# A change to a kernel

A Trainium2 kernel in raw Bass. Each change is traced through the code before it is run; then its result is given, and at the end why.

## The inputs

From the reference program:

~~~python
kernel_name = 'mk_audio_tower_d1_tok_audfeat256_r4_84e5c6'
~~~

The reference program's inputs, by name, type and shape:

~~~text
x: float32 [32, 256, 64]
L0_tok_w: float32 [64]
L0_tok_b: float32 [1]
L0_attn_Wq: float32 [64, 64]
L0_attn_bq: float32 [64]
L0_attn_Wk: float32 [64, 64]
L0_attn_bk: float32 [64]
L0_attn_Wv: float32 [64, 64]
L0_attn_bv: float32 [64]
L0_attn_Wo: float32 [64, 64]
L0_attn_bo: float32 [64]
L0_ffn_gamma: float32 [64]
L0_ffn_beta: float32 [64]
L0_ffn_Wr: float32 [64, 8]
L0_ffn_br: float32 [8]
L0_ffn_W1: float32 [8, 64, 128]
L0_ffn_b1: float32 [8, 128]
L0_ffn_W2: float32 [8, 128, 64]
L0_ffn_b2: float32 [8, 64]
~~~

## The kernel

This version passes the check below. Parts that the changes do not touch are left out, as marked.

~~~python
import concourse.bass as bass
from concourse import mybir
from concourse.alu_op_type import AluOpType as ALU
from contextlib import ExitStack
def audio_tower_kernel(
    nc: bass.Bass,
    x: bass.AP,
    tok_w: bass.AP,
    tok_b: bass.AP,
    Wq: bass.AP,
    bq: bass.AP,
    Wk: bass.AP,
    bk: bass.AP,
    Wv: bass.AP,
    bv: bass.AP,
    Wo: bass.AP,
    bo: bass.AP,
    gamma: bass.AP,
    beta: bass.AP,
    Wr: bass.AP,
    br: bass.AP,
    W1: bass.AP,
# ... lines 23 to 26 left out
):
    fp32 = mybir.dt.float32
    bf16 = mybir.dt.bfloat16
    ACT = mybir.ActivationFunctionType
    AX = mybir.AxisListType
    B, N, D = x.shape
    S = out.shape[1]
    P = 128
    T = N // P
    R = 2
    Q = S // R
    NE, HID = W1.shape[0], W1.shape[2]
    UB = 4
    UNITS = B // UB
    TU = UB * T
    C = 2 * S
    G = 4
    MB = 3
    VX = D + 2
    SCALE = float(D) ** -0.5
    EPS = 1e-5
    STAT = 6
    x_rows = x.rearrange("b (p t) d -> p b (t d)", t=T)
    out_rows = out.rearrange("b (p r) d -> p b (r d)", r=R)
    mixd = nc.dram_tensor("mixd", (UNITS, 2 * NE, C), fp32).ap()
    scored = nc.dram_tensor("scored", (UNITS, UB * N), fp32).ap()
    rdend = nc.dram_tensor("rdend", (UNITS, 2 * G, Q), fp32).ap()
    rstd2d = nc.dram_tensor("rstd2d", (UNITS, 2 * G, Q), fp32).ap()
    ctx = ExitStack()
    with ctx:
        def sb(name, shape, dt=fp32):
            return ctx.enter_context(nc.sbuf_tensor(name, shape, dt))
        def sem(name):
            return ctx.enter_context(nc.semaphore(name))
# ... lines 61 to 68 left out
        w_bc = sb("w_bc", [P, D])
# ... lines 70 to 101 left out
        X = sb("X", [P, B, T * D])
# ... lines 103 to 107 left out
        one_plus = [sb(f"one_plus{i}", [P, TU]) for i in range(2)]
# ... lines 109 to 112 left out
        plus2 = sb("plus2", [P, TU])
        eps_g = sb("eps_g", [P, TU])
# ... lines 115 to 118 left out
        XZ = [sb(f"XZ{i}", [P, TU, D]) for i in range(2)]
# ... lines 120 to 123 left out
        H = sb("H", [P, UNITS, C])
# ... lines 125 to 129 left out
        E = [sb(f"E{i}", [Q, 2, R, S]) for i in range(2)]
# ... lines 131 to 136 left out
        ET = [sb(f"ET{i}", [Q, 2, R * S]) for i in range(2)]
        OT = sb("OT", [P, C])
# ... lines 139 to 163 left out
        PD = [ctx.enter_context(nc.psum_tensor(f"PD{i}", [P, 2, 512], fp32)) for i in range(4)]
# ... lines 165 to 181 left out
        def scratch(i):
            return PD[0][0:Q, 1, i * 64:(i + 1) * 64].rearrange("p (g e) -> p g e", e=NE)
# ... lines 184 to 191 left out
        wbc_in, bcol_in, w2_in = sem("wbc_in"), sem("bcol_in"), sem("w2_in")
# ... lines 193 to 199 left out
        expneg_ok, gate_ok, xg_ok, cmp_ok, pick_ok = sem("expneg_ok"), sem("gate_ok"), sem("xg_ok"), sem("cmp_ok"), sem("pick_ok")
        srow_in = [sem(f"srow_in{i}") for i in range(2)]
        hTp_ok, hT_ok = sem("hTp_ok"), sem("hT_ok")
        stat_ok, spread_ok, inv_ok, xz_ok, zp_ok, z_ok = (
            sem("stat_ok"), sem("spread_ok"), sem("inv_ok"), sem("xz_ok"), sem("zp_ok"), sem("z_ok"))
        SPREAD = 8
# ... lines 206 to 216 left out
        TOP = 17
# ... lines 218 to 222 left out
        K = UNITS * NE
        def unit(s, lag):
            return s - lag if 0 <= s - lag < UNITS else None
        def tile(u):
            return slice(u * UB, (u + 1) * UB)
        def cols(pr, qt=0, n=1):
            c0 = pr * S + qt * Q
            return slice(c0, c0 + n * Q)
        halves = [slice(p * D, (p + 1) * D) for p in range(2)]
        def load_x(queue, u):
            queue.dma_start(X[:, tile(u), :], x_rows[:, tile(u), :]).then_inc(x_in[u], 16)
        def load_x0(queue, half):
            bs = slice(half * UB // 2, (half + 1) * UB // 2)
            queue.dma_start(X[:, bs, :], x_rows[:, bs, :]).then_inc(x_in[0], 16)
        def read_mix(queue, n, half):
            queue.wait_ge(mixd_ok, 16 * (n + 1))
            if n >= MB:
                queue.wait_ge(ye_ok, NE * (n - MB + 1))
            e0, e1 = half * NE // 2, (half + 1) * NE // 2
            for i, p in enumerate(halves):
                queue.dma_start(mb[n % MB][p, e0:e1, :].rearrange("p e c -> p (e c)"),
                                mixd[n, i * NE + e0:i * NE + e1, :].rearrange("e c -> (e c)").partition_broadcast(D))\
                    .then_inc(mb_in[n % MB][half], 16)
        @block.sync
        def _(sp):
            load_x0(sp, 0)
            sp.dma_start(w_bc[:, :], tok_w.partition_broadcast(P)).then_inc(wbc_in, 16)
            load_x(sp, 1)
            sp.dma_start(wo_nat[:, :], Wo).then_inc(attn_in, 16)
            for p in halves:
                sp.dma_start(bq_raw[p, :], bq.unsqueeze(1)).then_inc(attn_in, 16)
                sp.dma_start(bk_col[p, :], bk.unsqueeze(1)).then_inc(attn_in, 16)
            sp.dma_start(bv_col[:, :], bv.unsqueeze(1)).then_inc(attn_in, 16)
            sp.dma_start(vbias[:, D:D + 1], bq[0:1].partition_broadcast(Q)).then_inc(attn_in, 16)
            sp.dma_start(vbias[:, D + 1:VX], bk[0:1].partition_broadcast(Q)).then_inc(attn_in, 16)
            def write_scores(u):
                sp.wait_ge(scoreT_ok, u)
                sp.dma_start(scored[u].rearrange("(g p) -> g p", p=P), scoreT[:, :]).then_inc(scored_ok, 16)
            def read_scores(u):
                sp.wait_ge(scored_ok, 16 * u)
                if u >= 3:
                    sp.wait_ge(cmp_ok, TU * (u - 1))
                sp.dma_start(srow[u % 2][:, :, :].rearrange("p b n -> p (b n)"), scored[u].partition_broadcast(P))\
                    .then_inc(srow_in[u % 2], 16)
            def spread(dst, line, done):
                for i, p in enumerate(halves):
                    sp.dma_start(dst[p, :], line[i * G:(i + 1) * G, :].rearrange("g q -> (g q)").partition_broadcast(D))\
                        .then_inc(done, 16)
            def write_den(u):
                sp.wait_ge(rdenT_ok, u + 1)
                sp.dma_start(rdend[u], rdenT[:, :]).then_inc(rdend_ok, 16)
            def read_den(u):
                sp.wait_ge(rdend_ok, 16 * (u + 1))
                if u >= 1:
                    sp.wait_ge(attn_ok, u)
                spread(rdbc, rdend[u], rd_in)
            def write_std2(u):
                sp.wait_ge(rstd2T_ok, u + 1)
                sp.dma_start(rstd2d[u], rstd2T[:, :]).then_inc(rstd2d_ok, 16)
            def read_std2(u):
                sp.wait_ge(rstd2d_ok, 16 * (u + 1))
                if u >= 1:
                    sp.wait_ge(u_ok, u)
                spread(rbc2, rstd2d[u], rb2_in)
            def write_mix(n):
                sp.wait_ge(mT_ok, n + 1)
                sp.dma_start(mixd[n], mT[:, :]).then_inc(mixd_ok, 16)
            def store(n):
                sp.wait_ge(y_ok, n + 1)
                sp.dma_start(out_rows[:, tile(n), :],
                             y[n % 4][:, :, :, :, :].rearrange("q a p r d -> q (a p) (r d)")).then_inc(stored[n % 4], 16)
# ... lines 294 to 306 left out
            for p in halves:
                sp.dma_start(gamma_col[p, :], gamma.unsqueeze(1)).then_inc(late_in, 16)
            sp.dma_start(br_bc[:, :], br.partition_broadcast(Q)).then_inc(late_in, 16)
            sp.dma_start(w2_sb[:, :, :], W2.rearrange("e h d -> h e d")).then_inc(w2_in, 16)
            for s in range(UNITS):
# ... lines 312 to 348 left out
            for pr, done in enumerate((y_ok, last_y_ok)):
                sp.wait_ge(done, UNITS if pr == 0 else 1)
                b0 = (UNITS - 1) * UB + 2 * pr
                sp.dma_start(out_rows[:, b0:b0 + 2, :],
# ... lines 353 to 356 left out
        def _(pool):
# ... lines 358 to 366 left out
            pool.iota(falling[:, :], pattern=[[-1, NE]], base=NE, channel_multiplier=0,
                      allow_small_or_imprecise_dtypes=True).then_inc(pool_prep, 1)
            pool.wait_ge(wbc_in, 16)
            def weigh(u):
                pool.wait_ge(x_in[u], 16)
                if u >= 2:
                    pool.wait_ge(sc_ok, 2 * (u - 2) + 1)
                pool.tensor_tensor(xw[u % 2][:, :, :], X[:, tile(u), :].rearrange("p b (t d) -> p (b t) d", d=D),
                                   w_bc[:, None, :].to_broadcast([P, TU, D]), ALU.mult).then_inc(xw_ok, 1)
            def apply_gate(u):
                pool.wait_ge(gate_ok, 2 * (u + 1))
                pool.wait_ge(xz_ok, u + 1)
                if u >= 1:
                    pool.wait_ge(xw_ok, u)
                x_u = X[:, tile(u), :].rearrange("p b (t d) -> p (b t) d", d=D)
                pool.tensor_tensor(x_u, x_u, gate[u % 2][:, :, None].to_broadcast([P, TU, D]), ALU.mult).then_inc(xg_ok, 1)
            def inverse_std(u):
                st, done = stat[u % 2], SPREAD * u
                pool.wait_ge(stat_ok, u + 1)
                pool.tensor_tensor(apart[:, :], st[:, :, 1], st[:, :, 4], ALU.subtract).then_inc(spread_ok, 1)
                pool.wait_ge(gate_ok, 2 * u + 1)
                pool.tensor_tensor(plus2[:, :], one_plus[u % 2][:, :], one_plus[u % 2][:, :], ALU.mult).then_inc(spread_ok, 1)
                pool.tensor_tensor(inner[:, :], st[:, :, 2], st[:, :, 5], ALU.add).then_inc(spread_ok, 1)
                pool.wait_ge(spread_ok, done + 1)
                pool.tensor_tensor(apart2[:, :], apart[:, :], apart[:, :], ALU.mult).then_inc(spread_ok, 1)
                pool.wait_ge(spread_ok, done + 2)
                pool.tensor_scalar(eps_g[:, :], plus2[:, :], 4.0 * EPS, None, ALU.mult).then_inc(spread_ok, 1)
                pool.wait_ge(spread_ok, done + 5)
                pool.tensor_tensor(outer[:, :], apart2[:, :], eps_g[:, :], ALU.add).then_inc(spread_ok, 1)
                pool.wait_ge(spread_ok, done + 6)
                pool.tensor_scalar(outer16[:, :], outer[:, :], 16.0, None, ALU.mult).then_inc(spread_ok, 1)
                pool.wait_ge(spread_ok, done + 7)
                pool.tensor_tensor(spread64[:, :], outer16[:, :], inner[:, :], ALU.add).then_inc(spread_ok, 1)
                pool.wait_ge(spread_ok, done + 8)
                if u >= 1:
                    pool.wait_ge(xz_ok, u)
                pool.tensor_tensor(inv[:, :], spread64[:, :], neg_half[:, :], ALU.pow).then_inc(inv_ok, 1)
            def normalise(u):
                pool.wait_ge(inv_ok, u + 1)
                if u >= 2:
                    pool.wait_ge(zp_ok, u - 1)
                x_u = X[:, tile(u), :].rearrange("p b (t d) -> p (b t) d", d=D)
                pool.tensor_tensor(XZ[u % 2][:, :, :], x_u, inv[:, :, None].to_broadcast([P, TU, D]), ALU.mult).then_inc(xz_ok, 1)
            def inverse_std2(u):
                pool.wait_ge(veps2_ok, u + 1)
                if u >= 1:
                    pool.wait_ge(rstd2Tp_ok, u)
                pool.tensor_tensor(rstd2[:, :], veps2[:, :], neg_half[0:Q, :], ALU.pow).then_inc(rstd2_ok, 1)
            def scale_out(u):
                pool.wait_ge(OT_ok, u + 1)
                pool.wait_ge(rd_in, 32 * (u + 1))
                if u >= 1:
                    pool.wait_ge(h1_ok, u)
                pool.tensor_tensor(attn[:, :], OT[:, :], rdbc[:, :], ALU.mult).then_inc(attn_ok, 1)
            def gather(k):
                n, e = divmod(k, NE)
                pool.wait_ge(ye_ok, k + 1)
                if e == 0:
                    pool.wait_ge(h1_ok, n + 1)
                    if n >= 4:
                        pool.wait_ge(backp_ok, n - 3)
                else:
                    pool.wait_ge(acc_ok, k)
                pool.tensor_tensor(acc[n % 4][:, :], H[:, n, :] if e == 0 else acc[n % 4][:, :], ye[k % 4][:, :], ALU.add)\
                    .then_inc(acc_ok, 1)
# ... lines 432 to 465 left out
        def _(act):
            load_x0(act, 1)
            act.dma_start(b_col[:, :], tok_b.partition_broadcast(P)).then_inc(bcol_in, 16)
            act.dma_start(wq_nat[:, :, :], Wq.unsqueeze(1).to_broadcast([D, 2, D])).then_inc(w_in, 16)
            act.dma_start(wk_nat[:, :, :], Wk.unsqueeze(1).to_broadcast([D, 2, D])).then_inc(w_in, 16)
            act.dma_start(wv_nat[:, :, :], Wv.unsqueeze(1).to_broadcast([D, 2, D])).then_inc(w_in, 16)
            load_x(act, 2)
            def centre_weights():
                act.wait_ge(w_in, 48)
                for i, w in enumerate((wq_nat, wk_nat, wv_nat)):
                    if i >= 1:
                        act.wait_ge(flat_ok, i)
                    act.activation(flat[:, :], w[:, 0, :], ACT.Copy, scale=-1.0 / D,
                                   accum_out=neg_mean[:, i:i + 1]).then_inc(flat_ok, 1)
                for i, w in enumerate((wq_nat, wk_nat, wv_nat)):
                    act.wait_ge(flat_ok, i + 1)
                    act.activation(w_cen[i][:, :, :], w[:, :, :], ACT.Identity, bias=neg_mean[:, i:i + 1]).then_inc(cen_ok, 1)
            def prepare_attn():
                act.wait_ge(pe_prep, 1)
                act.wait_ge(dve_prep, 2)
                act.activation(woT[:, :], woT_ps, ACT.Copy).then_inc(act_prep, 1)
                for i, p in enumerate(halves):
                    act.activation(wq_bd[p, p], wqT_ps[p, :], ACT.Copy)
                    act.activation(wk_bd[p, p], wkT_ps[p, :], ACT.Copy)
                    act.activation(wv_bd[p, i, D:D + 1], wqT_ps[p, 0:1], ACT.Copy)
                    act.activation(wv_bd[p, i, D + 1:VX], wkT_ps[p, 0:1], ACT.Copy)
                act.wait_ge(pe_prep, 2)
                for i, p in enumerate(halves):
                    act.activation(wv_bd[p, i, 0:D], wv_ps[p, :], ACT.Copy)
                act.activation(vbias[:, 0:D], bv_ps, ACT.Copy).then_inc(act_prep, 1)
                act.activation(bq_col[:, :], bq_raw[:, :], ACT.Copy, scale=SCALE).then_inc(act_prep, 1)
            def prepare_ffn():
                act.wait_ge(w1_in, 16 * N_W1)
                act.wait_ge(late_in, 16 * N_LATE)
                act.activation(w1_g[:, :, :], w1_raw[:, :, :], ACT.Identity, scale=gamma_col[:, 0:1]).then_inc(act_prep, 1)
            def exp_neg(u):
                act.wait_ge(sc_ok, 2 * u + 2)
                if u >= 1:
                    act.wait_ge(gate_ok, 2 * u)
                act.activation(expneg[:, :], score[u % 3][:, :], ACT.Exp, scale=-1.0).then_inc(expneg_ok, 1)
            def copy_scoreT(u):
                act.wait_ge(scoreTp_ok, u)
                if u >= 2:
                    act.wait_ge(scored_ok, 16 * (u - 1))
                act.activation(scoreT[:, :], scoreT_ps, ACT.Copy).then_inc(scoreT_ok, 1)
            def copy_denT(u):
                act.wait_ge(rdenTp_ok, u + 1)
                if u >= 1:
                    act.wait_ge(rdend_ok, 16 * u)
                act.activation(rdenT[:, :], rdenT_ps[u], ACT.Copy).then_inc(rdenT_ok, 1)
            def copy_std2T(u):
                act.wait_ge(rstd2Tp_ok, u + 1)
                if u >= 1:
                    act.wait_ge(rstd2d_ok, 16 * u)
                act.activation(rstd2T[:, :], rstd2T_ps[u], ACT.Copy).then_inc(rstd2T_ok, 1)
            def copy_hT(u):
                act.wait_ge(hTp_ok, u + 1)
                if u == 0:
                    act.wait_ge(bo_in, 32)
                act.activation(H[:, u, :], hT_ps, ACT.Identity, bias=bo_col[:, 0:1]).then_inc(hT_ok, 1)
            def copy_z(u):
                act.wait_ge(zp_ok, u + 1)
                if u >= 2:
                    act.wait_ge(vp_ok, u - 1)
                act.activation(zT[u % 2][:, :], z_ps, ACT.Copy, scale=float(D) ** 0.5).then_inc(z_ok, 1)
            def copy_q(u):
                act.wait_ge(qkp_ok, u + 1)
                if u >= 1:
                    act.wait_ge(S_ok, 2 * u)
                act.activation(qT[:, :, :], qk_ps[:, :, 0:S], ACT.Identity, bias=bq_col[:, 0:1], scale=SCALE).then_inc(q_ok, 1)
            def copy_k(u):
                act.activation(kT[:, :, :], qk_ps[:, :, S:2 * S], ACT.Identity, bias=bk_col[:, 0:1]).then_inc(k_ok, 1)
            def softmax(u, pr, ps=range(2)):
                if u >= 1:
                    act.wait_ge(ETp_ok, 2 * (u - 1) + pr + 1)
                if u >= 2 and pr == 0:
                    act.wait_ge(rd_step, 3 * (u - 2) + 1)
                for p in ps:
                    act.wait_ge(max_ok, 4 * u + 2 * pr + p + 1)
                    for qt in range(R):
                        last = act.activation(E[pr][:, p, qt, :], S_ps[pr][:, p, qt * S:(qt + 1) * S], ACT.Exp,
                                              bias=nmax[pr][:, p * R + qt:p * R + qt + 1], scale=1.0,
                                              accum_out=den[u % 2][:, p, pr, qt:qt + 1])
                    if p == 1:
                        last.then_inc(exp_ok, 1)
            def copy_ET(u, pr):
                act.wait_ge(ETp_ok, 2 * u + pr + 1)
                if u >= 1:
                    act.wait_ge(OTp_ok, 2 * (u - 1) + pr + 1)
                act.activation(ET[pr][:, :, :], ET_ps, ACT.Copy).then_inc(ET_ok, 1)
            def copy_OT(u):
                act.wait_ge(OTp_ok, 2 * (u + 1))
                if u == UNITS - 1:
                    act.wait_ge(rdenTp_ok, u + 1)
                if u >= 1:
                    act.wait_ge(attn_ok, u)
                act.activation(OT[:, :], OT_ps, ACT.Copy).then_inc(OT_ok, 1)
            def squares2(u):
                act.wait_ge(c2p_ok, u + 1)
                if u >= 1:
                    act.wait_ge(var2p_ok, u)
                act.activation(sq2[:, :], c2_ps[u], ACT.Square, scale=((1.0 + EPS) / D) ** 0.5).then_inc(sq2_ok, 1)
            def gap_tanh(n):
                act.wait_ge(top, TOP * n + 13)
                act.activation(tanh[:, :], gap[:, :], ACT.Tanh, scale=0.5).then_inc(tanh_ok, 1)
            def copy_mT(n):
                act.wait_ge(mTp_ok, n + 1)
                if n >= 1:
                    act.wait_ge(mixd_ok, 16 * n)
                act.activation(mT[:, :], mT_ps, ACT.Copy, scale=0.5).then_inc(mT_ok, 1)
            def gelu(k):
                e = k % NE
                act.wait_ge(hidp_ok, k + 1)
                if k >= 4:
                    act.wait_ge(yp_ok, k - 3)
                act.activation(hid[k % 4][:, :, :], hid_ps[k % 2][:, :, 0:C], ACT.Gelu,
                               bias=b1_eff[:, e:e + 1]).then_inc(hid_ok, 1)
            def copy_y(n):
                act.wait_ge(backp_ok, n + 1)
                if n >= 4:
                    act.wait_ge(stored[n % 4], 16 * (n // 4))
                for pr in range(2):
                    last = act.activation(y[n % 4][:, pr, :, :, :].rearrange("q p r d -> q r p d"),
                                          back_ps.rearrange("q (a r p d) -> q a r p d", a=2, r=R, p=2)[:, pr],
                                          ACT.Copy)
                last.then_inc(y_ok, 1)
            def copy_last_y():
                act.wait_ge(backp_ok, UNITS)
                act.wait_ge(stored[3], 16 * (UNITS // 4 - 1))
                act.activation(y[3][:, 0, :, :, :].rearrange("q p r d -> q r p d"),
                               last_ps[0].rearrange("q (r p d) -> q r p d", r=R, p=2), ACT.Copy).then_inc(y_ok, 1)
            exp_neg(0)
            centre_weights()
            copy_scoreT(1)
            exp_neg(1)
            prepare_attn()
            load_x(act, 3)
            for s in range(UNITS):
                if (u := unit(s, 1)) is not None:
                    copy_ET(u, 0)
                copy_z(s)
                if (u := unit(s, -2)) is not None:
                    copy_scoreT(u)
                if (u := unit(s, 3)) is not None:
                    copy_std2T(u)
                if (u := unit(s, 1)) is not None:
                    copy_ET(u, 1)
                copy_hT(s)
                if (u := unit(s, -2)) is not None:
                    exp_neg(u)
                if (u := unit(s, -4)) is not None:
                    load_x(act, u)
                if (u := unit(s, 1)) is not None:
                    copy_denT(u)
                copy_q(s)
                copy_k(s)
                if s == UNITS - 1:
                    gap_tanh(0)
                if (u := unit(s, 2)) is not None:
                    squares2(u)
                if s == UNITS - 1:
                    copy_mT(0)
                softmax(s, 0)
                softmax(s, 1, [0])
                if (u := unit(s, 1)) is not None:
                    copy_OT(u)
                softmax(s, 1, [1])
                if s == 1:
                    prepare_ffn()
            act.wait_ge(dve_prep, 7)
            act.activation(warm[:, :], b1_eff[:, 0:1], ACT.Gelu)
            copy_ET(UNITS - 1, 1)
            for k in range(K):
                gelu(k)
                if k == 0:
                    copy_std2T(UNITS - 3)
                    gap_tanh(1)
                if k == 1:
                    copy_denT(UNITS - 1)
# ... lines 645 to 671 left out
        def _(pe):
            def prepare_attn():
                pe.wait_ge(attn_in, 16 * N_ATTN)
                pe.wait_ge(cen_ok, 3)
                pe.transpose(wqT_ps, w_cen[0][:, :, :].rearrange("o c d -> o (c d)"), ident[0:D, 0:D])
                pe.transpose(wkT_ps, w_cen[1][:, :, :].rearrange("o c d -> o (c d)"), ident[0:D, 0:D])
                pe.transpose(woT_ps, wo_nat[:, :], ident[0:D, 0:D]).then_inc(pe_prep, 1)
                pe.wait_ge(act_prep, 1)
                pe.matmul(wv_ps, w_cen[2][:, :, :].rearrange("o c d -> o (c d)"), woT[:, :], start=True, stop=True)
                pe.matmul(bv_ps, bv_col[:, 0:1].to_broadcast([D, Q]), woT[:, :], start=True, stop=True)\
                    .then_inc(pe_prep, 1)
            def expert_bias(e0, e1):
                pe.wait_ge(ffn_in, 16 * N_FFN)
                pe.wait_ge(w1_in, 16 * N_W1)
                for e in range(e0, e1):
                    pe.matmul(w1b_ps[:, e:e + 1], w1_raw[0:D, e, :], beta_col[:, :], start=True, stop=True)
            def prepare_ffn():
                pe.matmul(wrb_ps, beta_col[:, 0:1].to_broadcast([D, Q]), wr_raw[0:D, :], start=True, stop=True)
                pe.transpose(b1_ps, b1_nat[:, :], ident[0:NE, 0:NE])
                pe.transpose(b2_ps, b2_nat[:, :], ident[0:NE, 0:NE]).then_inc(pe_prep, 1)
            def spread_score0():
                pe.wait_ge(sc_ok, 2)
                for g in range(TU):
                    last = pe.transpose(line0_ps[:, g // 4, (g % 4) * P:(g % 4 + 1) * P],
                                        score[0][:, g:g + 1].to_broadcast([P, P]), ident[:, :])
                    if g % 4 == 3:
                        last.then_inc(line0_ok, 1)
            def turn_score(u):
                pe.wait_ge(sc_ok, 2 * u + 2)
                if u >= 2:
                    pe.wait_ge(scoreT_ok, u - 1)
                if u >= 3:
                    pe.wait_ge(exp_ok, 2 * (u - 2))
                pe.transpose(scoreT_ps, score[u % 3][:, :], ident[:, :]).then_inc(scoreTp_ok, 1)
            def select_z(u, pr):
                pe.wait_ge(pick_ok, 2 * u + pr + 1)
                pe.wait_ge(xz_ok, u + 1)
                if u >= 2:
                    pe.wait_ge(OT_ok, u - 1)
                for t in range(T):
                    for p in range(2):
                        g = (2 * pr + p) * T + t
                        last = pe.matmul(z_ps[halves[p], cols(pr, 0, R)], XZ[u % 2][:, g, :], pick[u % 2][:, g, :],
                                         start=(t == 0), stop=(t == T - 1))
                if pr == 1:
                    last.then_inc(zp_ok, 1)
            def select(u, pr):
                pe.wait_ge(xg_ok, u + 1)
                pe.wait_ge(z_ok, u + 1)
                for t in range(T):
                    for p in range(2):
                        b = 2 * pr + p
                        last = pe.matmul(hT_ps[halves[p], cols(pr, 0, R)], X[:, u * UB + b, t * D:(t + 1) * D],
                                         pick[u % 2][:, b * T + t, :], start=(t == 0), stop=(t == T - 1))
                if pr == 1:
                    last.then_inc(hTp_ok, 1)
            def turn_den(u):
                pe.wait_ge(rd_step, 3 * (u + 1))
                if 3 <= u < UNITS - 1:
                    pe.wait_ge(u_ok, u - 2)
                pe.transpose(rdenT_ps[u], rden_qk[:, :], ident[0:Q, 0:Q]).then_inc(rdenTp_ok, 1)
            def turn_std2(u):
                pe.wait_ge(rstd2_ok, u + 1)
                pe.transpose(rstd2T_ps[u], rstd2[:, :], ident[0:Q, 0:Q]).then_inc(rstd2Tp_ok, 1)
            def project(u):
                if u == 0:
                    pe.wait_ge(act_prep, 3)
                else:
                    pe.wait_ge(ET_ok, 2 * u)
                for i, w in enumerate((wq_bd, wk_bd)):
                    for pr in range(2):
                        for p in range(2):
                            last = pe.matmul(qk_ps[halves[p ^ pr], pr, i * S:(i + 1) * S], w[halves[p], halves[p]],
                                             zT[u % 2][halves[p], cols(pr, 0, R)], start=True, stop=True)
                last.then_inc(qkp_ok, 1)
            def values(u):
                pe.wait_ge(scoreT_ok, min(u + 2, UNITS - 1))
                if u >= 1:
                    pe.wait_ge(exp_ok, 2 * u)
                for pr in range(2):
                    for qt in range(R):
                        last = pe.matmul(v_ps[:, pr, qt * 2 * VX:(qt + 1) * 2 * VX], zT[u % 2][:, cols(pr, qt)],
                                         wv_bd[:, :, :].rearrange("p a c -> p (a c)"), start=True, stop=True)
                last.then_inc(vp_ok, 1)
            def scores(u, pr):
                pe.wait_ge(q_ok, u + 1)
                pe.wait_ge(k_ok, u + 1)
                if pr == 1:
                    pe.wait_ge(v_ok, 2 * (u + 1))
                for qt in range(R):
                    for p in range(2):
                        last = pe.matmul(S_ps[pr][:, p, qt * S:(qt + 1) * S], qT[halves[p ^ pr], pr, qt * Q:(qt + 1) * Q],
                                         kT[halves[p ^ pr], pr, :], start=True, stop=True)
                last.then_inc(S_ok, 1)
            def turn_exp(u, pr):
                pe.wait_ge(exp_ok, 2 * u + pr + 1)
                pe.wait_ge(k_ok, u + 1)
                if pr == 1:
                    pe.wait_ge(ET_ok, 2 * u + 1)
                for p in range(2):
                    for kt in range(R):
                        for qt in range(R):
                            last = pe.transpose(ET_ps[:, p, kt * S + qt * Q:kt * S + (qt + 1) * Q],
                                                E[pr][:, p, qt, kt * Q:(kt + 1) * Q], ident[0:Q, 0:Q])
                last.then_inc(ETp_ok, 1)
            def attend(u, pr):
                pe.wait_ge(ET_ok, 2 * u + pr + 1)
                pe.wait_ge(v_ok, 2 * (u + 1))
                if pr == 0:
                    pe.wait_ge(hT_ok, min(u + 2, UNITS))
                for kt in range(R):
                    for p in range(2):
                        last = pe.matmul(OT_ps[halves[p], cols(pr, 0, R)], v[u % 2][:, pr, kt, p, 0:D],
                                         ET[pr][:, p, kt * S:(kt + 1) * S], start=(kt == 0), stop=(kt == R - 1))
                last.then_inc(OTp_ok, 1)
            def centre2(u):
                pe.wait_ge(h1_ok, u + 1)
                if u <= 1:
                    pe.wait_ge(dve_prep, 7)
                else:
                    pe.wait_ge(u_ok, u - 1 if u < UNITS - 2 else u)
                if u + 1 < UNITS - 1:
                    pe.wait_ge(rdenT_ok, u + 2)
                pe.matmul(c2_ps[u], center[:, :], H[:, u, :], start=True, stop=True).then_inc(c2p_ok, 1)
            def variance2(u):
                pe.wait_ge(sq2_ok, u + 1)
                for g in range(G):
                    last = pe.matmul(var2_ps[u].rearrange("q (p g) -> q p g", g=G)[:, :, g], sq2[:, g * Q:(g + 1) * Q], ones2[:, :],
                                     start=True, stop=True)
                last.then_inc(var2p_ok, 1)
            def logits(n):
                pe.wait_ge(u_ok, n + 1)
                if n == 0:
                    pe.wait_ge(dve_prep, 8)
                else:
                    pe.wait_ge(mT_ok, n)
                for g in range(G):
                    last = pe.matmul(lg_ps[:, 2 * g:2 * g + 2, :], uT[:, n, g * Q:(g + 1) * Q],
                                     wr_bd[:, :, :].rearrange("p a e -> p (a e)"), start=True, stop=True)
                last.then_inc(lgp_ok, 1)
            def turn_mix(n):
                pe.wait_ge(top, TOP * (n + 1))
                for g in range(G):
                    last = pe.transpose(mT_ps[:, g * Q:(g + 1) * Q],
                                        mix[:, 2 * g:2 * g + 2, :].rearrange("q a e -> q (a e)"), ident[0:Q, 0:Q])
                last.then_inc(mTp_ok, 1)
# ... lines 818 to 845 left out
                last.then_inc(yp_ok, 1)
            def turn_back(n):
                pe.wait_ge(acc_ok, NE * (n + 1))
                if n == 0:
                    pe.wait_ge(u_ok, UNITS)
                else:
                    pe.wait_ge(y_ok, n)
                for g in range(G):
                    last = pe.transpose(back_ps[:, g * P:(g + 1) * P], acc[n % 4][:, g * Q:(g + 1) * Q], ident[:, :])
                last.then_inc(backp_ok, 1)
            pe.wait_ge(pool_prep, 4)
            spread_score0()
            turn_score(1)
            prepare_attn()
            for s in range(UNITS):
                select_z(s, 0)
                select_z(s, 1)
                if (u := unit(s, -2)) is not None:
                    turn_score(u)
                if s == UNITS - 1:
                    logits(0)
                if (u := unit(s, 3)) is not None:
                    turn_std2(u)
                if (u := unit(s, 1)) is not None:
                    turn_exp(u, 1)
                select(s, 0)
                select(s, 1)
                if (u := unit(s, 1)) is not None:
                    turn_den(u)
                project(s)
                if (u := unit(s, 2)) is not None:
                    centre2(u)
                values(s)
                scores(s, 0)
                if (u := unit(s, 1)) is not None:
                    attend(u, 0)
                scores(s, 1)
                if s == UNITS - 1:
                    turn_mix(0)
                if (u := unit(s, 1)) is not None:
                    attend(u, 1)
                if (u := unit(s, 2)) is not None:
                    variance2(u)
                if s == 1:
                    pe.wait_ge(rdenT_ok, 1)
                    expert_bias(0, NE)
                    prepare_ffn()
                turn_exp(s, 0)
            logits(1)
            turn_exp(UNITS - 1, 1)
            hidden(0)
            attend(UNITS - 1, 0)
            hidden(1)
            attend(UNITS - 1, 1)
            turn_den(UNITS - 1)
            turn_std2(UNITS - 3)
            for k in range(2, K, 2):
# ... lines 903 to 906 left out
                if k == 2:
                    turn_mix(1)
                if k == 6:
                    centre2(UNITS - 2)
# ... lines 911 to 937 left out
        def _(dve):
# ... lines 939 to 947 left out
            def weigh0():
                dve.wait_ge(x_in[0], 32)
                dve.wait_ge(wbc_in, 16)
                dve.tensor_tensor(xw[0][:, :, :], X[:, tile(0), :].rearrange("p b (t d) -> p (b t) d", d=D),
                                  w_bc[:, None, :].to_broadcast([P, TU, D]), ALU.mult).then_inc(xw0_ok, 1)
            def score_sum(u):
                if u == 0:
                    dve.wait_ge(xw0_ok, 1)
                else:
                    dve.wait_ge(xw_ok, u)
                    dve.wait_ge(sc_ok, 2 * u)
                dve.tensor_reduce(ssum[:, :], xw[u % 2][:, :, :], AX.X, ALU.add).then_inc(sc_ok, 1)
                dve.wait_ge(sc_ok, 2 * u + 1)
                if u >= 3:
                    if u >= 4:
                        dve.wait_ge(scoreTp_ok, u - 3)
                    dve.wait_ge(expneg_ok, u - 2)
                    dve.wait_ge(cmp_ok, TU * (u - 2))
                dve.tensor_tensor(score[u % 3][:, :], ssum[:, :], b_col[:, 0:1].to_broadcast([P, TU]), ALU.add).then_inc(sc_ok, 1)
            def gate_value(u):
                dve.wait_ge(expneg_ok, u + 1)
                if u >= 2:
                    dve.wait_ge(spread_ok, SPREAD * (u - 1))
                dve.tensor_scalar(one_plus[u % 2][:, :], expneg[:, :], 1.0, None, ALU.add).then_inc(gate_ok, 1)
                dve.wait_ge(gate_ok, 2 * u + 1)
                if u >= 2:
                    dve.wait_ge(xg_ok, u - 1)
                dve.reciprocal(gate[u % 2][:, :], one_plus[u % 2][:, :]).then_inc(gate_ok, 1)
            tie_sb = tie[:, :, :].rearrange("p a b -> p (a b)")
            def compare(u, pr):
# ... lines 978 to 990 left out
            def one_hot(u, prs=(0, 1)):
                dve.wait_ge(cmp_ok, TU * u + 4 * (prs[-1] + 1))
                if u >= 2:
                    dve.wait_ge(hTp_ok, u - 1)
                gs, n = slice(4 * prs[0], 4 * (prs[-1] + 1)), 4 * len(prs)
                dve.tensor_tensor(pick[u % 2][:, gs, :], row_no[:, None, :].to_broadcast([P, n, S]),
                                  rank_ps[u % 2][:, gs, None].to_broadcast([P, n, S]), ALU.is_equal)\
                    .then_inc(pick_ok, len(prs))
            def statistics(u):
                dve.wait_ge(x_in[u], 32 if u == 0 else 16)
                if u >= 2:
                    dve.wait_ge(spread_ok, SPREAD * (u - 1))
                for g in range(TU):
                    b, t = divmod(g, T)
                    last = dve.bn_stats(stat[u % 2][:, g, :], X[:, u * UB + b, t * D:(t + 1) * D])
                last.then_inc(stat_ok, 1)
            def copy_v(u):
                dve.wait_ge(vp_ok, u + 1)
                if u >= 2:
                    dve.wait_ge(OTp_ok, 2 * (u - 1))
                    dve.wait_ge(rd_step, 3 * (u - 1))
                for pr in range(2):
                    dve.tensor_tensor(v[u % 2][:, pr, :, :, :].rearrange("q r p c -> q (r p) c"),
                                      v_ps[:, pr, :].rearrange("q (g c) -> q g c", c=VX),
                                      vbias[:, None, :].to_broadcast([Q, 2 * R, VX]), ALU.add).then_inc(v_ok, 1)
            def row_max(u, pr):
                dve.wait_ge(S_ok, 2 * u + pr + 1)
                if u >= 1:
                    dve.wait_ge(exp_ok, 2 * (u - 1) + pr + 1)
                for p in range(2):
                    dve.tensor_reduce(nmax[pr][:, p * R:(p + 1) * R], S_ps[pr][:, p, :].rearrange("q (r s) -> q r s", r=R),
                                      AX.X, ALU.max, negate=True).then_inc(max_ok, 1)
            def one_over_den(u):
                vu = v[u % 2][:, :, :, :, :].rearrange("q a r p c -> q p (a r) c")
                by_p = [a[:, :].rearrange("q (p g) -> q p g", g=G) for a in (rden, rden_q, rden_qk)]
                dve.wait_ge(exp_ok, 2 * (u + 1))
                dve.reciprocal(rden[:, :], den[u % 2][:, :, :, :].rearrange("q p a r -> q (p a r)")).then_inc(rd_step, 1)
                dve.wait_ge(rd_step, 3 * u + 1)
                dve.wait_ge(v_ok, 2 * (u + 1))
                dve.scalar_tensor_tensor(out=by_p[1], in0=vu[:, :, :, D], scalar=0.0, in1=by_p[0],
                                         op0=ALU.not_equal, op1=ALU.mult).then_inc(rd_step, 1)
                dve.wait_ge(rd_step, 3 * u + 2)
                if u >= 1:
                    dve.wait_ge(rdenTp_ok, u)
                dve.scalar_tensor_tensor(out=by_p[2], in0=vu[:, :, :, D + 1], scalar=0.0, in1=by_p[1],
                                         op0=ALU.not_equal, op1=ALU.mult).then_inc(rd_step, 1)
            def residual(u):
                dve.wait_ge(attn_ok, u + 1)
                dve.tensor_tensor(H[:, u, :], H[:, u, :], attn[:, :], ALU.add).then_inc(h1_ok, 1)
            def var_eps2(u):
                dve.wait_ge(var2p_ok, u + 1)
                if u >= 1:
                    dve.wait_ge(rstd2_ok, u)
                dve.tensor_scalar(veps2[:, :], var2_ps[u], EPS * EPS, None, ALU.add).then_inc(veps2_ok, 1)
            def normalise2(u):
                dve.wait_ge(rb2_in, 32 * (u + 1))
                dve.tensor_tensor(uT[:, u, :], c2_ps[u], rbc2[:, :], ALU.mult).then_inc(u_ok, 1)
            def prepare_router():
                dve.wait_ge(ffn_in, 16 * N_FFN)
                dve.wait_ge(late_in, 16 * N_LATE)
                for i, p in enumerate(halves):
                    dve.tensor_scalar(wr_bd[p, i, :], wr_raw[p, :], gamma_col[p, 0:1], None, ALU.mult)
            def prepare_ffn():
                dve.wait_ge(pe_prep, 3)
                dve.wait_ge(late_in, 16 * N_LATE)
                dve.tensor_copy(b1_T[:, :], b1_ps).then_inc(dve_prep, 1)
                dve.tensor_copy(b2_col[:, :], b2_ps)
                dve.wait_ge(dve_prep, 6)
                dve.tensor_tensor(br_eff[:, :], wrb_ps, br_bc[:, :], ALU.add)
                dve.tensor_tensor(b1_eff[:, :], w1b_ps, b1_T[:, :], ALU.add).then_inc(dve_prep, 1)
            def copy_ET0(u):
                dve.wait_ge(ETp_ok, 2 * u + 1)
                dve.wait_ge(OTp_ok, 2 * (u - 1) + 1)
                dve.tensor_copy(ET[0][:, :, :], ET_ps).then_inc(ET_ok, 1)
            def bc(a):
                return a[:, :, None].to_broadcast([Q, 2 * G, NE])
            def route(n, part):
                done = TOP * n
                if part == 0:
                    dve.wait_ge(lgp_ok, n + 1)
                    dve.tensor_tensor(lg[:, :, :], lg_ps, br_eff[:, None, :].to_broadcast([Q, 2 * G, NE]), ALU.add)\
                        .then_inc(top, 1)
                    dve.wait_ge(top, done + 1)
                    dve.tensor_reduce(top1_s, lg[:, :, :], AX.X, ALU.max).then_inc(top, 1)
                    dve.wait_ge(top, done + 2)
                    dve.tensor_tensor(is1[:, :, :], lg[:, :, :], bc(top1_s), ALU.is_equal).then_inc(top, 1)
                    dve.wait_ge(top, done + 3)
                    dve.tensor_tensor(pr1[:, :, :], is1[:, :, :], fall_s[:, None, :].to_broadcast([Q, 2 * G, NE]), ALU.mult)\
                        .then_inc(top, 1)
                if part == 1:
                    dve.wait_ge(top, done + 4)
                    dve.tensor_reduce(pm1_s, pr1[:, :, :], AX.X, ALU.max).then_inc(top, 1)
                    dve.wait_ge(top, done + 5)
                    dve.tensor_tensor(sel1_s, pr1[:, :, :], bc(pm1_s), ALU.is_equal).then_inc(top, 1)
                    dve.wait_ge(top, done + 6)
                    dve.scalar_tensor_tensor(out=lg2_s, in0=sel1_s, scalar=-3e38, in1=lg[:, :, :],
                                             op0=ALU.mult, op1=ALU.add).then_inc(top, 1)
                    dve.wait_ge(top, done + 7)
                    dve.tensor_reduce(top2[:, :], lg2_s, AX.X, ALU.max).then_inc(top, 1)
                if part == 2:
                    dve.wait_ge(top, done + 8)
                    dve.tensor_tensor(is2[:, :, :], lg2_s, bc(top2[:, :]), ALU.is_equal).then_inc(top, 1)
                    dve.tensor_tensor(gap[:, :], top1_s, top2[:, :], ALU.subtract).then_inc(top, 1)
                    dve.wait_ge(top, done + 9)
                    dve.tensor_tensor(pr2[:, :, :], is2[:, :, :], fall_s[:, None, :].to_broadcast([Q, 2 * G, NE]), ALU.mult)\
                        .then_inc(top, 1)
                    dve.wait_ge(top, done + 11)
                    dve.tensor_reduce(pm2_s, pr2[:, :, :], AX.X, ALU.max).then_inc(top, 1)
                    dve.wait_ge(top, done + 12)
                    dve.tensor_tensor(sel2[:, :, :], pr2[:, :, :], bc(pm2_s), ALU.is_equal).then_inc(top, 1)
                if part == 3:
                    dve.wait_ge(top, done + 13)
                    dve.tensor_tensor(both_s, sel1_s, sel2[:, :, :], ALU.add).then_inc(top, 1)
                    dve.tensor_tensor(diff_s, sel1_s, sel2[:, :, :], ALU.subtract).then_inc(top, 1)
                    dve.wait_ge(top, done + 15)
                    dve.wait_ge(tanh_ok, n + 1)
                    dve.tensor_tensor(lean[:, :, :], diff_s, bc(tanh[:, :]), ALU.mult).then_inc(top, 1)
                    dve.wait_ge(top, done + 16)
                    if n >= 1:
                        dve.wait_ge(mTp_ok, n)
                    dve.tensor_tensor(mix[:, :, :], both_s, lean[:, :, :], ALU.add).then_inc(top, 1)
            def weighted(k):
                n, e = divmod(k, NE)
                dve.wait_ge(yp_ok, k + 1)
                if e % (NE // 2) == 0:
                    dve.wait_ge(mb_in[n % MB][e // (NE // 2)], 32 * (n // MB + 1))
                if k >= 4:
                    dve.wait_ge(acc_ok, k - 3)
                dve.scalar_tensor_tensor(out=ye[k % 4][:, :], in0=y_ps[k % 2], scalar=b2_col[:, e:e + 1],
                                         in1=mb[n % MB][:, e, :], op0=ALU.add, op1=ALU.mult).then_inc(ye_ok, 1)
            dve.wait_ge(pool_prep, 2)
            dve.tensor_copy(tie_ps, tie[:, :, :].rearrange("p a b -> p (a b)")).then_inc(dve_prep, 1)
            dve.wait_ge(dve_prep, 2)
            dve.memset(block_mean[halves[0], halves[0]], 1.0 / D)
            dve.memset(block_mean[halves[1], halves[1]], 1.0 / D)
            dve.memset(ones2[halves[0], 0:1], 1.0)
            dve.memset(ones2[halves[1], 1:2], 1.0).then_inc(dve_prep, 1)
            dve.wait_ge(pool_prep, 4)
            dve.wait_ge(dve_prep, 4)
            dve.tensor_tensor(center[:, :], ident[:, :], block_mean[:, :], ALU.subtract).then_inc(dve_prep, 1)
            weigh0()
            dve.wait_ge(bcol_in, 16)
            score_sum(0)
            statistics(0)
            score_sum(1)
            gate_value(0)
            for pr in range(2):
                compare(0, pr)
                one_hot(0, [pr])
            score_sum(2)
            gate_value(1)
            statistics(1)
            for s in range(UNITS):
                if s == 2:
                    prepare_ffn()
                    prepare_router()
                if (u := unit(s, 2)) is not None:
                    residual(u)
                if s == UNITS - 1:
                    route(0, 0)
                if (u := unit(s, 1)) is not None:
                    one_over_den(u)
                if (u := unit(s, -1)) is not None:
                    compare(u, 0)
                    compare(u, 1)
                    one_hot(u)
                if s == UNITS - 2:
                    dve.wait_ge(pick_ok, 2 * UNITS)
                    dve.tensor_copy(fall_s, falling[:, :]).then_inc(dve_prep, 1)
                    dve.wait_ge(dve_prep, 8)
                if s == UNITS - 1:
                    route(0, 1)
                    route(0, 2)
                    route(0, 3)
                copy_v(s)
                row_max(s, 0)
# ... lines 1167 to 1173 left out
                if (u := unit(s, -2)) is not None:
                    gate_value(u)
                    statistics(u)
            copy_ET0(UNITS - 1)
            route(1, 0)
# ... lines 1179 to 1212 left out
_INS = ['x', 'L0_tok_w', 'L0_tok_b', 'L0_attn_Wq', 'L0_attn_bq', 'L0_attn_Wk', 'L0_attn_bk', 'L0_attn_Wv',
        'L0_attn_bv', 'L0_attn_Wo', 'L0_attn_bo', 'L0_ffn_gamma', 'L0_ffn_beta', 'L0_ffn_Wr', 'L0_ffn_br',
        'L0_ffn_W1', 'L0_ffn_b1', 'L0_ffn_W2', 'L0_ffn_b2']
KEPT = 0.8
def kernel(**inputs):
# ... lines 1218 to 1223 left out
    for name in _INS:
        a = _np.ascontiguousarray(inputs[name])
        arrays[f"in_{name}"] = a
        args.append(nc.dram_tensor(f"in_{name}", a.shape, _mybir.dt.from_np(a.dtype), kind="ExternalInput").ap())
    b, n, d = inputs['x'].shape
    args.append(nc.dram_tensor("out_0", (b, max(1, int(n * KEPT)), d), _mybir.dt.float32, kind="ExternalOutput").ap())
# ... lines 1230 to 1233 left out
~~~

## The check

Each version is built for the chip and then run in the instruction-level simulator with its race detector on. The run must end, and the outputs must be finite and agree with the reference within bounds. A version can fail by a data race, a semaphore race, a deadlock, NaN or inf, wrong values, a read of memory that it has not written, or a refusal by the build. The simulator fills memory that was never written with NaN and refuses most reads of bytes that still belong to an earlier tile.

## Change 1, to the kernel above

~~~diff
--- before.py
+++ after.py
@@ -245,8 +245,8 @@
                     .then_inc(mb_in[n % MB][half], 16)
         @block.sync
         def _(sp):
+            sp.dma_start(w_bc[:, :], tok_w.partition_broadcast(P)).then_inc(wbc_in, 16)
             load_x0(sp, 0)
-            sp.dma_start(w_bc[:, :], tok_w.partition_broadcast(P)).then_inc(wbc_in, 16)
             load_x(sp, 1)
             sp.dma_start(wo_nat[:, :], Wo).then_inc(attn_in, 16)
             for p in halves:
@@ -384,13 +384,13 @@
                 st, done = stat[u % 2], SPREAD * u
                 pool.wait_ge(stat_ok, u + 1)
                 pool.tensor_tensor(apart[:, :], st[:, :, 1], st[:, :, 4], ALU.subtract).then_inc(spread_ok, 1)
-                pool.wait_ge(gate_ok, 2 * u + 1)
-                pool.tensor_tensor(plus2[:, :], one_plus[u % 2][:, :], one_plus[u % 2][:, :], ALU.mult).then_inc(spread_ok, 1)
                 pool.tensor_tensor(inner[:, :], st[:, :, 2], st[:, :, 5], ALU.add).then_inc(spread_ok, 1)
                 pool.wait_ge(spread_ok, done + 1)
                 pool.tensor_tensor(apart2[:, :], apart[:, :], apart[:, :], ALU.mult).then_inc(spread_ok, 1)
-                pool.wait_ge(spread_ok, done + 2)
-                pool.tensor_scalar(eps_g[:, :], plus2[:, :], 4.0 * EPS, None, ALU.mult).then_inc(spread_ok, 1)
+                pool.wait_ge(gate_ok, 2 * u + 1)
+                pool.tensor_tensor(plus2[:, :], one_plus[u % 2][:, :], one_plus[u % 2][:, :], ALU.mult).then_inc(spread_ok, 1)
+                pool.wait_ge(spread_ok, done + 4)
+                pool.tensor_scalar(eps_g[:, :], plus2[:, :], 4.0 * EPS, 1e30, ALU.mult, ALU.min).then_inc(spread_ok, 1)
                 pool.wait_ge(spread_ok, done + 5)
                 pool.tensor_tensor(outer[:, :], apart2[:, :], eps_g[:, :], ALU.add).then_inc(spread_ok, 1)
                 pool.wait_ge(spread_ok, done + 6)
@@ -610,21 +610,24 @@
                     copy_std2T(u)
                 if (u := unit(s, 1)) is not None:
                     copy_ET(u, 1)
-                copy_hT(s)
+                if s >= 1:
+                    copy_hT(s)
                 if (u := unit(s, -2)) is not None:
                     exp_neg(u)
                 if (u := unit(s, -4)) is not None:
                     load_x(act, u)
                 if (u := unit(s, 1)) is not None:
                     copy_denT(u)
+                if s == UNITS - 1:
+                    gap_tanh(0)
                 copy_q(s)
                 copy_k(s)
-                if s == UNITS - 1:
-                    gap_tanh(0)
                 if (u := unit(s, 2)) is not None:
                     squares2(u)
                 if s == UNITS - 1:
                     copy_mT(0)
+                if s == 0:
+                    copy_hT(s)
                 softmax(s, 0)
                 softmax(s, 1, [0])
                 if (u := unit(s, 1)) is not None:
@@ -706,6 +709,8 @@
             def select_z(u, pr):
                 pe.wait_ge(pick_ok, 2 * u + pr + 1)
                 pe.wait_ge(xz_ok, u + 1)
+                if u == 1:
+                    pe.wait_ge(hT_ok, u)
                 if u >= 2:
                     pe.wait_ge(OT_ok, u - 1)
                 for t in range(T):
@@ -734,6 +739,7 @@
                 pe.wait_ge(rstd2_ok, u + 1)
                 pe.transpose(rstd2T_ps[u], rstd2[:, :], ident[0:Q, 0:Q]).then_inc(rstd2Tp_ok, 1)
             def project(u):
+                pe.wait_ge(z_ok, u + 1)
                 if u == 0:
                     pe.wait_ge(act_prep, 3)
                 else:
@@ -858,30 +864,34 @@
             turn_score(1)
             prepare_attn()
             for s in range(UNITS):
+                if s == UNITS - 1:
+                    logits(0)
                 select_z(s, 0)
                 select_z(s, 1)
                 if (u := unit(s, -2)) is not None:
                     turn_score(u)
-                if s == UNITS - 1:
-                    logits(0)
                 if (u := unit(s, 3)) is not None:
                     turn_std2(u)
                 if (u := unit(s, 1)) is not None:
                     turn_exp(u, 1)
-                select(s, 0)
-                select(s, 1)
+                if s >= 1:
+                    select(s, 0)
+                    select(s, 1)
                 if (u := unit(s, 1)) is not None:
                     turn_den(u)
                 project(s)
                 if (u := unit(s, 2)) is not None:
                     centre2(u)
+                if s == UNITS - 1:
+                    turn_mix(0)
                 values(s)
                 scores(s, 0)
+                if s == 0:
+                    select(s, 0)
+                    select(s, 1)
                 if (u := unit(s, 1)) is not None:
                     attend(u, 0)
                 scores(s, 1)
-                if s == UNITS - 1:
-                    turn_mix(0)
                 if (u := unit(s, 1)) is not None:
                     attend(u, 1)
                 if (u := unit(s, 2)) is not None:
@@ -1128,10 +1138,10 @@
             dve.wait_ge(pool_prep, 4)
             dve.wait_ge(dve_prep, 4)
             dve.tensor_tensor(center[:, :], ident[:, :], block_mean[:, :], ALU.subtract).then_inc(dve_prep, 1)
+            statistics(0)
             weigh0()
             dve.wait_ge(bcol_in, 16)
             score_sum(0)
-            statistics(0)
             score_sum(1)
             gate_value(0)
             for pr in range(2):
@@ -1144,10 +1154,10 @@
                 if s == 2:
                     prepare_ffn()
                     prepare_router()
+                if s == UNITS - 1:
+                    route(0, 0)
                 if (u := unit(s, 2)) is not None:
                     residual(u)
-                if s == UNITS - 1:
-                    route(0, 0)
                 if (u := unit(s, 1)) is not None:
                     one_over_den(u)
                 if (u := unit(s, -1)) is not None:
~~~

### Trace

1. The hunks, in diff order.
 - SP queue: the `w_bc` load (`wbc_in`) goes ahead of `load_x0(sp, 0)` (`x_in[0]`).
 - Pool `inverse_std`: `plus2` moves behind `inner` and `apart2`. The wait before `eps_g` goes from `done + 2` to `done + 4`, and `eps_g` gains a second op, `min` with 1e30.
 - ACT: `copy_hT(0)` moves behind `copy_k(0)`. `gap_tanh(0)` moves ahead of `copy_q` at the last s.
 - PE `select_z`: new wait `hT_ok >= 1` for u == 1. `project`: new wait `z_ok >= u + 1`.
 - PE loop: `logits(0)` goes ahead of `select_z`, `select(0, *)` behind `scores(0, 0)`, and `turn_mix(0)` ahead of `values`.
 - DVE: `statistics(0)` goes ahead of `weigh0`, and `route(0, 0)` ahead of `residual`.

2. SP order. `w_bc` is guarded by `wbc_in` 16 in `weigh0` and on Pool. `x_in[0]` still gets 16 from SP and 16 from ACT, and both DVE readers wait for 32. The counts do not depend on which load lands first. Closed.

3. `inverse_std` counts. The increments for one unit are now apart 1, inner 2, apart2 3, plus2 4, eps_g 5, outer 6, outer16 7, spread64 8, so SPREAD = 8 still holds. At u = 0, `apart2` waits 1 (apart), `eps_g` waits 4 (plus2 is the fourth), `outer` waits 5 (which covers apart2 and eps_g), and `spread64` waits 7 with inner at 2. At u = 1, done = 8 and the same offsets apply. Every increment comes from Pool, whose queue the Trainium skill describes as strict FIFO per core. Completion counts when all eight cores are done, so these counts name the intended producers.
 WAR: `inner`(u) overwrites what spread64(u-1) read. The wait for `done + 8` at unit u-1 precedes it. `one_plus[u % 2]` is rewritten by DVE only after `SPREAD * (u - 1)`, so the later read of it is still covered.

4. The new `min`. Can the clamp alter a value? `plus2` is (1 + exp(-score))², and 4·EPS times that reaches 1e30 only when exp(-score) is near 1.6e17. At that point the value dominates the variance and the gated row is close to nothing. Ordinary scores never reach it. All operands are fp32 in SBUF, which Pool may access, and two-op tensor_scalar is an ordinary form. Closed.

5. Can `plus2` placed later stall Pool? It waits `gate_ok >= 2u + 1`, from `gate_value(u)`. At u = 0 DVE runs `statistics(0)`, `weigh0`, `score_sum(0)`, `score_sum(1)`, `gate_value(0)`, and none of these waits on `spread_ok`. At u = 2 `gate_value(2)` waits `spread_ok >= 8`, which is unit 0's total. There is no cycle.

6. PE s = 0 with `select(0)` late. The order is select_z(0), turn_score(2), project(0), values(0), scores(0,0), select(0), scores(0,1). `project` reads `zT[0]`; the `z_ok` wait used to arrive through `select`, and is now `pe.wait_ge(z_ok, u + 1)`. The pool_prep 4 and act_prep 3 waits still stand for the weights. `scores(0,0)` needs q_ok 1 and k_ok 1. ACT runs copy_z(0), copy_scoreT(2), exp_neg(2), load_x(4), copy_q(0), copy_k(0), then copy_hT(0), so q and k come before the wait on `hTp_ok`. Does exp_neg(2) stall? It needs sc_ok 6 (score_sum(2), before the DVE loop) and gate_ok 4 (gate_value(1), likewise). `values(0)` needs scoreT_ok 2, from copy_scoreT(2), issued earlier. `select(0)` needs xg_ok 1, from Pool's `apply_gate(0)`, whose waits are gate_ok 2 and xz_ok 1. Pool's call order is left out, but neither count depends on `select(0)` or `copy_hT(0)`.

7. Readers of the hT bank. `select` waits on z_ok and `attend` on hT_ok, which points to z, hT and OT sharing space. Does select_z(1) overwrite hT before copy_hT(0) reads it? Formerly q_ok 1 implied that copy had been done; now it does not. The added `if u == 1: pe.wait_ge(hT_ok, u)` replaces it. For u = 2, OT_ok 1 follows attend(0), which waited hT_ok 2. At s = 1 copy_hT(1) keeps its old place before copy_q.
 H[:, 0, :] is next touched by `residual(0)` after attn_ok 1, which follows OT_ok 1 and hence hT_ok 2. `pick[0]` is rewritten by one_hot(2) after hTp_ok 1. All ordered.

8. The last s, call it L = UNITS-1, for deadlock. `logits(0)` waits u_ok 1 and dve_prep 8, the latter incremented at s = L-1 on DVE. PE has by then ended s = L-1, none of whose printed waits needs residual(L-2). DVE then does route(0,0) (lgp_ok 1), residual(L-2), one_over_den(L-1) and route(0,1..3). Part 3 needs tanh_ok 1. ACT reaches gap_tanh(0) after copy_hT(L) and copy_denT(L-1), which need select(L) and turn_den(L-1), both before turn_mix on PE. turn_den(L-1) needs rd_step 3L, from one_over_den(L-1), ahead of routes 1 to 3. gap_tanh needs top 13, from part 2, which precedes part 3. turn_mix(0) then needs top 17, all of it reachable. centre2(L-2) needs h1_ok L-1, from the residual, whose attn_ok comes from work begun at L-1. copy_mT(0) follows squares2(L-2), whose c2p comes ahead of turn_mix on PE. The chain closes without a cycle.

9. PSUM place of `mT_ps`. Could turn_mix(0) overwrite `qk_ps` before copy_q and copy_k? The new order drops both the k_ok wait in `scores` and the place of gap_tanh behind copy_k. This would be fatal if mT_ps lay in the qk banks. The definitions of mT_ps, lg_ps and qk_ps are left out.
 The printed evidence: `logits(1)` waits mT_ok 1, which fits lg and mT sharing a bank. `logits(0)` waits dve_prep 8, the write of `fall_s` after all picks. In the old order logits(0) was followed by turn_exp(L-1, 1), which fills both ET banks, with no wait for DVE to read `lg_ps`. If ET and qk share banks, as `project`'s wait on ET_ok suggests, lg there would have been unsafe. A bank shared with the DVE scratch (PD[0], bank 1) fits best: DVE leaves it at top 17 and PE enters it then. The question stays partly open.

10. `logits(0)` ahead of select_z(L). What it loses is OT_ok L-1 and xz_ok L+1. z space is live around it in both orders, and dve_prep 8 is the wait that fits its bank. route(0,0) earlier on DVE places the lg read before h1_ok, so centre2 is ordered behind that read. `statistics(0)` early only needs x_in[0] 32, and stat_ok counts 1.

11. Weighing. No semaphore total changed, and each lost transitive order that is printed has a matching new wait. The riskiest new access is turn_mix(0) writing `mT_ps` while copy_q and copy_k may still read `qk_ps`. It is closed if mT lies in the scratch bank, as step 9 infers: `mT_ps` is then apart from `qk_ps`, and `pe.wait_ge(top, TOP * (n + 1))` orders turn_mix(0) behind DVE's use of that bank in `route(0, *)`. The second is select_z(1) over hT, closed by `pe.wait_ge(hT_ok, u)`. A pass is forecast; a data race in PSUM would be the likeliest failure.

Verdict before the run: it passes the check (chance of passing: 77 in 100).

### Result

The version passed the check. It also gave the right result on a Trainium2 chip.

## Why change 1 passed

A near version failed with a data race:

~~~text
RaceCondition: Single-core race (core 0)
WRITE(zT0) without proper synchronization with prior op READ(zT0) which is PE instruction #28, but this WRITE is only synchronized with PE instructions through #22.
Prior Instruction I-1492 :  PE Matmult out=[dt.float32@PD1_set+204:[[1024, 64], [1, 204]]] in=[dt.float32@zT0_set:[[408, 64], [1, 204]], dt.float32@wk_bd_set:[[128, 64], [1, 64]]] start_tensor_calc=True stop_tensor_calc=True tile_size=(64, 64) tile_position=(0, 0) 
Current Instruction I-771 : ACT Activation wait:S[zp_ok]>=1 out=[dt.float32@zT0_set:[[408, 128], [1, 408]]] in=[dt.float32@PD0_set:[[1024, 128], [1, 408]], 0, 8, 0] func=ActivationFunctionType.Copy  update:S[z_ok]++1
~~~

From that version to this one:

~~~diff
--- before.py
+++ after.py
@@ -740,4 +740,5 @@
                 pe.transpose(rstd2T_ps[u], rstd2[:, :], ident[0:Q, 0:Q]).then_inc(rstd2Tp_ok, 1)
             def project(u):
+                pe.wait_ge(z_ok, u + 1)
                 if u == 0:
                     pe.wait_ge(act_prep, 3)
~~~

The easiest break was `project(0)` reading `zT[0]`. PE used to run `select(0, 0)` first, and its `pe.wait_ge(z_ok, u + 1)` came before the projection. The change moves `select(0, *)` behind `scores(0, 0)`. The remaining u == 0 wait, `act_prep` 3, is raised by `prepare_attn` before ACT issues `copy_z(0)`, so it says nothing about `zT[0]`. The new `pe.wait_ge(z_ok, u + 1)` in `project` restores the order, and `values(0)` follows on PE. For s >= 1, `select(s, 0)` still precedes `project(s)` and already waits `z_ok`.

The near version differs by that one line. Its message names both sides: the `copy_z(0)` activation, with `zp_ok` >= 1 and `z_ok` ++1, writes `zT0`; a PE matmult with `wk_bd` reads `zT0`, as in `project`. The write is ordered only behind PE instruction #22, likely the last `select_z` matmul, and not behind #28. On a chip the projection could take stale bytes; not run.

The deciding rule comes from the code and the message: a PE read of an ACT-written buffer must be ordered behind that write, here by a wait on its semaphore, `z_ok`. The Trainium skill likewise says engines synchronize only through semaphores.

The other moved use, `select_z(1)` after the later `copy_hT(0)`, is held by `pe.wait_ge(hT_ok, u)`. The printed order seems to hold it too: `turn_exp(0, 0)` runs earlier on PE and waits `exp_ok` 1, which ACT raises in `softmax(0, 0)`, behind `copy_hT(0)`. A version without the `hT_ok` wait was not run.

The trace in hindsight. The forecast was right. Step 6 decided it: it names the `z_ok` wait lost with `select` and the line in `project` that replaces it. Step 11 is false in "each lost transitive order that is printed has a matching new wait". `turn_mix(0)` loses the `q_ok` and `k_ok` waits of `scores` at the last s, as step 9 itself says of `k_ok`, and the diff adds only the `hT_ok` and `z_ok` waits. Steps 7 and 11 credit the order of `select_z(1)` to the `hT_ok` wait alone and miss the `exp_ok` 1 wait in `turn_exp(0, 0)`. Steps 7, 9 and 10 rest on left-out PSUM definitions. The message puts the `zp_ok` source in `PD0` and the `wk_bd` output in `PD1`, but does not place `mT_ps` or `lg_ps`. The simulator pass settles that its race detector found no conflict there; which bank holds `mT_ps` stays open.

To carry over. When a consumer is moved later on its engine, list the waits inside it and check whether work that now runs earlier was relying on them, above all on the first trip, where the order differs from the other trips.
